# A change to a kernel

A Trainium2 kernel in Tile for eight cores. Each change is traced through the code before it is run; then its result is given, and at the end why.

## The inputs

From the reference program:

~~~python
kernel_name = 'mk_decoder_preln_d1_seqx_r4_6318ef'
~~~

The reference program's inputs, by name, type and shape, before any split over the cores:

~~~text
x: bfloat16 [8, 256, 512]
ctx_512: bfloat16 [8, 256, 128]
L0_attn_W_qkv: bfloat16 [512, 4096]
L0_attn_W_z: bfloat16 [512, 2048]
L0_attn_W_b: bfloat16 [512, 16]
L0_attn_W_a: bfloat16 [512, 16]
L0_attn_conv_w: bfloat16 [4096, 4]
L0_attn_dt_bias: bfloat16 [16]
L0_attn_A_log: bfloat16 [16]
L0_attn_norm_weight: bfloat16 [128]
L0_attn_W_out: bfloat16 [2048, 512]
L0_xattn_Wc: bfloat16 [512, 512]
L0_xattn_bc: bfloat16 [512]
L0_ffn_w_gate: bfloat16 [2048, 512]
L0_ffn_w_up: bfloat16 [2048, 512]
L0_ffn_w_down: bfloat16 [512, 2048]
~~~

## The kernel

This version passes the check below. Parts that the changes do not touch are left out, as marked.

~~~python
import math
import ml_dtypes
import numpy as np
import concourse.bass as bass
from concourse import mybir
F32 = mybir.dt.float32
BF = mybir.dt.bfloat16
I32 = mybir.dt.int32
I16 = mybir.dt.int16
ACTF = mybir.ActivationFunctionType
OP = mybir.AluOpType
X = mybir.AxisListType.X
ALL8 = ("core_a", "core_b", "hbm")
def input_shard_spec():
    return {
        "x": (ALL8, None, None),
        "ctx_512": (ALL8, None, None),
        "L0_ffn_w_gate": (ALL8, None),
        "L0_ffn_w_up": (ALL8, None),
        "L0_ffn_w_down": (None, ALL8),
    }
def _const_blob():
    parts, offs = [], {}
    def add(name, a):
        offs[name] = (sum(p.shape[1] for p in parts), a.shape[1])
        full = np.zeros((128, a.shape[1]), np.float32)
        full[: a.shape[0]] = a
        parts.append(full)
    r = np.arange(128)
    add("ident", np.eye(128))
    add("tri", (r[:, None] <= r[None, :]).astype(np.float32))
    add("istack", np.concatenate([np.eye(64), np.eye(64)], 0))
    j, i = r[:, None], r[None, :]
    neg = np.concatenate([np.where(j < i, 0.0, -1e6), np.where(j <= i, 0.0, -1e6)], 1)
    add("neg", neg)
    rr, cc = np.arange(64)[:, None], np.arange(64)[None, :]
    for s in (1, 2, 4, 8, 16, 32):
        off = (rr // (2 * s) == cc // (2 * s)) & (rr % (2 * s) >= s) & (cc % (2 * s) < s)
        m = (off | (rr == cc)).astype(np.float32)
        add(f"mz{s}", np.concatenate([m, m], 0))
        if s == 1:
            add("mu1", np.concatenate([m.T, m.T], 0))
    sel = np.zeros((48, 16, 128), np.float32)
    for h in range(16):
        sel[[h, 16 + h, 32 + h], h, :] = 1.0
    add("sel", sel.reshape(48, -1))
    blob = np.concatenate(parts, 1).astype(ml_dtypes.bfloat16)
    return blob, offs
def kernel(tc, ins, outs):
    nc = tc.nc
    v, act, pool_e, pe = nc.vector, nc.scalar, nc.gpsimd, nc.tensor
    blob, offs = _const_blob()
    cdram = nc.inline_tensor(blob, name="kconsts")
    PS = bass.MemoryType.PSUM
    import contextlib
    with contextlib.ExitStack() as es:
        es.enter_context(nc.allow_low_precision(reason="powers of two and a bf16 row max are exact"))
        pc = es.enter_context(tc.tile_pool(name="pc", bufs=1))
        pw = es.enter_context(tc.tile_pool(name="pw", bufs=2))
        p1cm = tc.tile_pool(name="p1", bufs=1)
        p1 = p1cm.__enter__()
        ps = es.enter_context(tc.tile_pool(name="ps", bufs=6, space=PS))
        def bank(dt=F32):
            return ps.tile([128, 512 if dt == F32 else 1024], dt, name="bank", tag="bank")
        def acc():
            return ps.tile([128, 512], F32, name="accb", tag="acc", bufs=2)
# ... lines 67 to 73 stand in the diff
        cw = pc.tile([128, 32, 4], BF, name="cw")
        nc.scalar.dma_start(out=cw[:], in_=ins["L0_attn_conv_w"].rearrange("(m p) j -> p m j", p=128))
        wab = pc.tile([128, 4, 32], BF, name="wab")
        nc.scalar.dma_start(out=wab[:, :, 0:16], in_=ins["L0_attn_W_a"].rearrange("(k p) h -> p k h", p=128))
        nc.scalar.dma_start(out=wab[:, :, 16:32], in_=ins["L0_attn_W_b"].rearrange("(k p) h -> p k h", p=128))
        dtb = pc.tile([128, 16], BF, name="dtb")
        nc.scalar.dma_start(out=dtb[:], in_=ins["L0_attn_dt_bias"][:].partition_broadcast(128))
        alog = pc.tile([128, 16], BF, name="alog")
        nc.scalar.dma_start(out=alog[:], in_=ins["L0_attn_A_log"][:].partition_broadcast(128))
        nw = pc.tile([128, 1], BF, name="nw")
        nc.scalar.dma_start(out=nw[:], in_=ins["L0_attn_norm_weight"][:].rearrange("(p o) -> p o", o=1))
        ctx_t = pc.tile([128, 2, 128], BF, name="ctx_t")
# ... lines 86 to 103 stand in the diff
        wo_r = ins["L0_attn_W_out"].rearrange("(k p) n -> p k n", p=128)
        for n in range(4):
            nc.sync.dma_start(out=wo[:, n * 4 : n * 4 + 4, :], in_=wo_r[:, n * 4 : n * 4 + 4, :])
        ident = C("ident")
        eps = pc.tile([128, 4], F32, name="eps")
        pool_e.memset(eps[:, 0:1], 1e-5)
        pool_e.memset(eps[:, 1:2], 1e-6)
        pool_e.memset(eps[:, 2:3], 1e-6)
        mhalf = pc.tile([128, 4], F32, name="mhalf")
        pool_e.memset(mhalf[:], -0.5)
        onesb = pc.tile([128, 128], BF, name="onesb")
        pool_e.memset(onesb[:], 1.0)
        onesf = pc.tile([128, 128], F32, name="onesf")
        pool_e.memset(onesf[:], 1.0)
        trif = pc.tile([128, 128], F32, name="trif")
# ... lines 119 to 126 stand in the diff
            mv = pw.tile([128, 2], F32, name="ln_mv")
            v.bn_aggr(out=mv[:], in_=st[:])
            rs = pw.tile([128, 1], F32, name="ln_rs")
            pool_e.tensor_tensor(out=rs[:], in0=mv[:, 1:2], in1=eps[:, 0:1], op=OP.add)
            pool_e.tensor_tensor(out=rs[:], in0=rs[:], in1=mhalf[:, 0:1], op=OP.pow)
            v.tensor_scalar(out=dst, in0=src, scalar1=mv[:, 0:1], scalar2=rs[:, 0:1], op0=OP.subtract, op1=OP.mult)
        def transpose4(dst, src, copy=None):
            b = bank(BF)
            for k in range(4):
                pe.transpose(b[:, k * 128 : (k + 1) * 128], src[:, k * 128 : (k + 1) * 128], ident)
            (copy or v.tensor_copy)(dst, b[:, 0:512].rearrange("p (k t) -> p k t", k=4))
        xnT = p1.tile([128, 4, 256], BF, name="xnT")
        for c in range(2):
            xn = pw.tile([128, 512], BF, name="xn")
            layernorm(xn[:], xin[:, c, :])
            transpose4(xnT[:, :, c * 128 : (c + 1) * 128], xn[:])
        ea = pc.tile([128, 16], F32, name="ea")
        act.activation(ea[:], alog[:], ACTF.Exp)
        gp = bank()
        for c in range(2):
            for k in range(4):
                pe.matmul(gp[:, c * 32 : c * 32 + 32], lhsT=xnT[:, k, c * 128 : (c + 1) * 128], rhs=wab[:, k, :], start=k == 0, stop=k == 3)
        gpv = gp[:, 0:64].rearrange("p (c n) -> p c n", c=2)
        spi = pc.tile([128, 2, 32], F32, name="spi")
        v.tensor_tensor(out=spi[:, :, 0:16], in0=gpv[:, :, 0:16], in1=dtb[:].unsqueeze(1).to_broadcast([128, 2, 16]), op=OP.add)
        v.tensor_scalar(out=spi[:, :, 16:32], in0=gpv[:, :, 16:32], scalar1=-1.0, scalar2=None, op0=OP.mult)
        spo = pc.tile([128, 2, 32], F32, name="spo")
        act.activation(spo[:], spi[:], ACTF.Softplus)
        gg = pc.tile([128, 2, 16], F32, name="gg")
        v.tensor_tensor(out=gg[:], in0=spo[:, :, 0:16], in1=ea[:].unsqueeze(1).to_broadcast([128, 2, 16]), op=OP.mult)
        v.tensor_scalar(out=gg[:], in0=gg[:], scalar1=-1.0, scalar2=-87.0, op0=OP.mult, op1=OP.max)
        beta = pc.tile([128, 2, 16], F32, name="beta")
        act.activation(beta[:], spi[:, :, 16:32], ACTF.Tanh, scale=-0.5)
        v.tensor_scalar(out=beta[:], in0=beta[:], scalar1=0.5, scalar2=0.5, op0=OP.mult, op1=OP.add)
        gcp = bank()
        gc = gcp[:, 0:32].rearrange("p (c h) -> p c h", c=2)
        pe.matmul(gc[:, 0, :], lhsT=trif[:], rhs=gg[:, 0, :], start=True, stop=True)
        pe.matmul(gc[:, 1, :], lhsT=onesf[:], rhs=gg[:, 0, :], start=True, stop=False)
        pe.matmul(gc[:, 1, :], lhsT=trif[:], rhs=gg[:, 1, :], start=False, stop=True)
        G = pc.tile([128, 2, 16], F32, name="G")
# ... lines 167 to 175 stand in the diff
            ev[0] += 1
            if ev[0] % 2:
# ... lines 178 to 235 stand in the diff
        def perhead(a):
            return lnr[:, :, a, :].unsqueeze(3).to_broadcast([128, 2, 8, 2])
        def hv(ap):
            return ap.rearrange("p c (g n) -> p c g n", n=2)
        bcol = pc.tile([128, 2, 16], F32, name="bcol")
        asum = pc.tile([128, 2, 2, 16], F32, name="asum")
        for c in range(2):
            lk = lnr[:, c, 0, :].unsqueeze(2).to_broadcast([128, 8, 2])
            lq = lnr[:, c, 1, :].unsqueeze(2).to_broadcast([128, 8, 2])
            def g2(ap):
                return ap.rearrange("p (g n) -> p g n", n=2)
            v.tensor_tensor(out=g2(bcol[:, c, :]), in0=lk, in1=g2(G[:, c, :]), op=OP.subtract)
            v.tensor_tensor(out=g2(asum[:, c, 0, :]), in0=lk, in1=g2(G[:, c, :]), op=OP.add)
            v.tensor_tensor(out=g2(asum[:, c, 1, :]), in0=lq, in1=g2(G[:, c, :]), op=OP.add)
        v.tensor_tensor(out=asum[:, :, 0, :], in0=asum[:, :, 0, :], in1=spo[:, :, 16:32], op=OP.subtract)
        v.tensor_scalar(out=asum[:, :, 1, :], in0=asum[:, :, 1, :], scalar1=math.log(128.0**-0.5), scalar2=None, op0=OP.add)
        asp = pc.tile([128, 4, 48], BF, name="asp")
        af = asum[:].rearrange("p c a h -> p (c a) h")
        v.tensor_copy(asp[:, :, 0:16], af)
        r1 = pc.tile([128, 4, 16], F32, name="r1")
        v.tensor_tensor(out=r1[:], in0=af, in1=asp[:, :, 0:16], op=OP.subtract)
        v.tensor_copy(asp[:, :, 16:32], r1[:])
        v.tensor_tensor(out=asp[:, :, 32:48], in0=r1[:], in1=asp[:, :, 16:32], op=OP.subtract)
        aT = pc.tile([48, 2, 256], BF, name="aT")
        b = bank(BF)
        for ca in range(4):
            pe.transpose(b[0:48, ca * 128 : (ca + 1) * 128], asp[:, ca, :], ident)
        for c in range(2):
            v.tensor_copy(aT[:, :, c * 128 : (c + 1) * 128], b[0:48, c * 256 : (c + 1) * 256].rearrange("p (a t) -> p a t", a=2))
# ... lines 265 to 304 stand in the diff
        for c in range(2):
            pe.transpose(b[:, c * 128 : (c + 1) * 128], ctx_t[:, c, :], ident)
        v.tensor_copy(ctxT[:], b[:, 0:256])
        kblk = pc.tile([128, 4, 4, 256], BF, name="kblk")
        pool_e.memset(kblk[:], 0.0)
        vE = pc.tile([128, 2, 4, 33], BF, name="vE")
        pool_e.memset(vE[:, :, :, 32:33], 1.0)
        for c in range(2):
            v.tensor_copy(vE[:, c, :, 0:32], ctx_t[:, c, :].rearrange("p (g d) -> p g d", g=4))
        for g in range(4):
            rep = pw.tile([128, 4, 32], BF, name="rep")
            v.tensor_copy(rep[:], ident[:, 32 * g : 32 * g + 32].unsqueeze(1).to_broadcast([128, 4, 32]))
            b = bank()
            pe.matmul(b[:, 0:256], lhsT=rep[:].rearrange("p a d -> p (a d)"), rhs=ctxT[:], start=True, stop=True)
            for q in range(4):
                v.tensor_copy(kblk[32 * q : 32 * q + 32, g, q, :], b[32 * q : 32 * q + 32, 0:256])
        wcT = pc.tile([128, 4, 512], BF, name="wcT")
        for k in range(4):
            transpose4(wcT[:, :, k * 128 : (k + 1) * 128], wc[:, k, :])
        p1cm.__exit__(None, None, None)
        p2 = es.enter_context(tc.tile_pool(name="p2", bufs=1, reuse_waits="tile"))
        pdcm = tc.tile_pool(name="pd", bufs=2, reuse_waits="tile")
        pd = pdcm.__enter__()
        wall = p2.tile([128, 8, 3072], BF, name="wall")
        groups = [list(range(8))]
        with tc.collective(replica_groups=groups, shared_outs=[wall[:]], sems=1) as cc:
            inc = cc.remote_dma_broadcast_einops(wall[:], wT[:], remote_sem=cc.sems[0], repeat="R p f -> S p R f")
            cc.wait_inc(cc.sems[0], 16, acquire=[wall[:]])
        td = p2.tile([128, 8, 2, 2, 128], BF, name="td")
        pool_e.memset(td[64:128, :, :, :, 0:64], 0.0)
        wacc = [acc(), acc()]
        H2 = (slice(0, 64), slice(64, 128))
        def delta_pair(g, lane):
            def T(shape, dt, name):
                if name in ("raw", "ex", "osq", "oss", "orl", "og", "ogT"):
                    return pd.tile(shape, dt, name=name, tag=name, bufs=2)
                return pd.tile(shape, dt, name=f"{name}_{lane}", tag=f"{name}_{lane}", bufs=2 if name in ("z", "xu") else 1)
            raw = T([128, 768], BF, "raw")
            b = bank()
            pe.matmul(b[:], lhsT=kq[:, g, 0, 0:128], rhs=kq[:, g, :, :], start=True, stop=True)
            act.activation(raw[:, 0:512], b[:], ACTF.Copy)
            yield
            b = bank()
            pe.matmul(b[:, 0:256], lhsT=kq[:, g, 0, 128:256], rhs=kq[:, g, :, 128:256], start=True, stop=True)
            v.tensor_copy(raw[:, 512:768], b[:, 0:256])
            w = T([128, 2, 768], BF, "w")
            ex = T([128, 2, 768], BF, "ex")
            for n in range(2):
                h = 2 * g + n
                yield
                e0 = bank()
                pe.matmul(e0[:], lhsT=sel(h), rhs=aT[:], start=True, stop=True)
                pe.matmul(e0[:].rearrange("p (a i) -> p a i", a=2)[:, :, 0:128], lhsT=ident, rhs=C("neg").rearrange("p (a i) -> p a i", a=2), start=False, stop=True, skip_group_check=True)
                act.activation(ex[:, n, 0:512], e0[:], ACTF.Exp, bias=bcol[:, 0, h : h + 1])
                yield
                e1 = bank()
                pe.matmul(e1[:, 0:256], lhsT=sel(h), rhs=aT[:, :, 128:256], start=True, stop=False)
                pe.matmul(e1[:, 0:256], lhsT=ident, rhs=C("neg"), start=False, stop=True)
                act.activation(ex[:, n, 512:768], e1[:, 0:256], ACTF.Exp, bias=bcol[:, 1, h : h + 1])
                v.tensor_tensor(out=w[:, n, :], in0=ex[:, n, :], in1=raw[:], op=OP.mult)
            bm = T([128, 2, 2, 64], BF, "bm")
            for hf in range(2):
                for c in range(2):
                    pool_e.tensor_tensor(
                        out=bm[H2[hf], :, c, :],
                        in0=C("istack")[H2[hf]].unsqueeze(1).to_broadcast([64, 2, 64]),
                        in1=w[H2[hf], :, c * 512 + hf * 64 : c * 512 + hf * 64 + 64],
                        op=OP.subtract,
                    )
            bmf = bm[:].rearrange("p n c i -> p (n c) i")
            def mask(name):
                return C(name).unsqueeze(1).to_broadcast([128, 4, 64])
            u0 = T([128, 4, 64], BF, "u0")
            pool_e.tensor_tensor(out=u0[:], in0=bmf, in1=mask("mu1"), op=OP.mult)
            Xc, Uc = None, u0[:]
            for s in (1, 2, 4, 8, 16, 32):
                yield
                b = bank()
                zp = b[:, 0:256].rearrange("p (q i) -> p q i", q=4)
                for q in range(4):
                    for hf in range(2):
                        rhs = C("istack")[H2[hf]] if s == 1 else Xc[H2[hf], q, :]
                        pe.matmul(zp[H2[hf], q, :], lhsT=bmf[H2[hf], q, :], rhs=rhs, start=True, stop=True)
                z = T([128, 4, 64], BF, "z")
                v.tensor_tensor(out=z[:], in0=zp, in1=mask(f"mz{s}"), op=OP.mult)
# ... lines 390 to 393 left out
                b = bank()
                xp = b[:].rearrange("p (q a i) -> p q a i", q=4, a=2)
                for q in range(4):
                    for hf in range(2):
                        pe.matmul(xp[H2[hf], q, 0, :], lhsT=Uc[H2[hf], q, :], rhs=z[H2[hf], q, :], start=True, stop=True)
                        pe.matmul(xp[H2[hf], q, 1, :], lhsT=z[H2[hf], q, :], rhs=Uc[H2[hf], q, :], start=True, stop=True)
                xu = T([128, 4, 2, 64], BF, "xu")
                act.activation(xu[:], xp, ACTF.Copy)
                Xc, Uc = xu[:, :, 0, :], xu[:, :, 1, :]
            t4 = td[:, g].rearrange("p n c i -> p (n c) i")
            v.tensor_copy(t4[0:64, :, 0:64], Uc[0:64])
            v.tensor_copy(t4[64:128, :, 64:128], Uc[64:128])
            yield
            b = bank()
            zp = b[:, 0:256].rearrange("p (q i) -> p q i", q=4)
            for q in range(4):
                n, c = divmod(q, 2)
                pe.matmul(zp[64:128, q, :], lhsT=w[0:64, n, c * 512 + 64 : c * 512 + 128], rhs=Xc[0:64, q, :], start=True, stop=True)
            z21 = T([128, 4, 64], BF, "z21")
            act.activation(z21[64:128], zp[64:128], ACTF.Copy, scale=-1.0)
            yield
            b = bank()
            up = b[:, 0:256].rearrange("p (q i) -> p q i", q=4)
            for q in range(4):
                pe.matmul(up[0:64, q, :], lhsT=z21[64:128, q, :], rhs=Uc[64:128, q, :], start=True, stop=True)
            act.activation(t4[0:64, :, 64:128], up[0:64], ACTF.Copy)
            yield
            b = bank()
            for n in range(2):
                pe.matmul(b[:, n * 128 : (n + 1) * 128], lhsT=td[:, g, n, 0, :], rhs=vs[:, 0, 2 * g + n, :], start=True, stop=True)
            v0 = T([128, 2, 128], BF, "v0")
            act.activation(v0[:], b[:, 0:256].rearrange("p (n d) -> p n d", n=2), ACTF.Copy)
            yield
            b = bank()
            for n in range(2):
                pe.matmul(b[:, n * 128 : (n + 1) * 128], lhsT=w[:, n, 128:256], rhs=v0[:, n, :], start=True, stop=True)
            rr = T([128, 2, 128], BF, "rr")
            v.tensor_tensor(out=rr[:], in0=vs[:, 1, 2 * g : 2 * g + 2, :], in1=b[:, 0:256].rearrange("p (n d) -> p n d", n=2), op=OP.subtract)
            yield
            b = bank()
            for n in range(2):
                pe.matmul(b[:, n * 128 : (n + 1) * 128], lhsT=td[:, g, n, 1, :], rhs=rr[:, n, :], start=True, stop=True)
            v1 = T([128, 2, 128], BF, "v1")
            act.activation(v1[:], b[:, 0:256].rearrange("p (n d) -> p n d", n=2), ACTF.Copy)
            yield
            ob = bank()
            o4 = ob[:].rearrange("p (c n d) -> p c n d", c=2, n=2)
            for n in range(2):
                pe.matmul(o4[:, 0, n, :], lhsT=w[:, n, 256:384], rhs=v0[:, n, :], start=True, stop=True)
                pe.matmul(o4[:, 1, n, :], lhsT=w[:, n, 384:512], rhs=v0[:, n, :], start=True, stop=False)
                pe.matmul(o4[:, 1, n, :], lhsT=w[:, n, 640:768], rhs=v1[:, n, :], start=False, stop=True)
            osq = T([128, 512], BF, "osq")
            act.activation(osq[:], ob[:], ACTF.Square)
            oss = T([128, 4], F32, "oss")
            v.tensor_reduce(out=oss[:], in_=osq[:].rearrange("p (q d) -> p q d", q=4), axis=X, op=OP.add)
            orl = T([128, 4], F32, "orl")
            pool_e.tensor_scalar(out=orl[:], in0=oss[:], scalar1=1.0 / 128, scalar2=1e-6, op0=OP.mult, op1=OP.add)
            pool_e.tensor_tensor(out=orl[:], in0=orl[:], in1=mhalf[:], op=OP.pow)
            og = T([128, 2, 2, 128], BF, "og")
            for c in range(2):
                for n in range(2):
                    h = 2 * g + n
                    v.scalar_tensor_tensor(out=og[:, c, n, :], in0=o4[:, c, n, :], scalar=orl[:, 2 * c + n : 2 * c + n + 1], in1=zs[:, c, h * 128 : (h + 1) * 128], op0=OP.mult, op1=OP.mult)
            yield
            b = bank(BF)
            for n in range(2):
                for c in range(2):
                    o = (n * 2 + c) * 128
                    pe.transpose(b[:, o : o + 128], og[:, c, n, :], ident)
            ogT = T([128, 2, 256], BF, "ogT")
            act.activation(ogT[:], b[:, 0:512].rearrange("p (n t) -> p n t", n=2), ACTF.Copy, scale=nwf[:, 0:1])
            for c in range(2):
                for n in range(2):
                    h = 2 * g + n
                    pe.matmul(wacc[c][:], lhsT=ogT[:, n, c * 128 : (c + 1) * 128], rhs=wo[:, h, :], start=h == 0, stop=h == 15)
        LANES = 4
        STAGGER = 6
        todo = list(range(8))
        live = []
        tick = 0
        while todo or live:
            if todo and len(live) < LANES and tick % STAGGER == 0:
                used = {l for _, l in live}
                lane = next(l for l in range(LANES) if l not in used)
                live.append((delta_pair(todo.pop(0), lane), lane))
            tick += 1
            for it in list(live):
                if next(it[0], "end") == "end":
                    live.remove(it)
        pdcm.__exit__(None, None, None)
# ... lines 484 to 540 stand in the diff
        for c in range(2):
            dacc = acc()
            for n in range(4):
                gb, ub = bank(), bank()
                for k in range(4):
                    pe.matmul(gb[:], lhsT=xqT[:, k, c * 128 : (c + 1) * 128], rhs=wall[:, 2 * n : 2 * n + 2, k * 256 : (k + 1) * 256], start=k == 0, stop=k == 3)
                for k in range(4):
                    pe.matmul(ub[:], lhsT=xqT[:, k, c * 128 : (c + 1) * 128], rhs=wall[:, 2 * n : 2 * n + 2, 1024 + k * 256 : 1024 + (k + 1) * 256], start=k == 0, stop=k == 3)
                sg = pf.tile([128, 512], BF, name="sg")
                act.activation(sg[:], gb[:], ACTF.Silu)
# ... lines 551 to 557 stand in the diff
                    ic = n * 4 + k
                    pe.matmul(dacc[:], lhsT=iqT[:, k, :], rhs=wall[:, ic // 2, 2048 + (ic % 2) * 512 : 2048 + (ic % 2) * 512 + 512], start=ic == 0, stop=ic == 15)
            v.tensor_tensor(out=mine[:, c, :], in0=dacc[:], in1=x3[:, c, :], op=OP.add)
            with tc.collective(replica_groups=groups, shared_outs=[every[c][:]], sems=1) as cc:
                cc.remote_dma_broadcast_einops(every[c][:], mine[:, c, :], remote_sem=cc.sems[0], repeat="R p f -> S p R f")
                cc.wait_inc(cc.sems[0], 16, acquire=[every[c][:]])
            nc.sync.dma_start(out=outs[0].rearrange("r (c p) f -> c p r f", c=2)[c], in_=every[c][:])
~~~

## The check

Each version is built for the chip and then run in the instruction-level simulator with its race detector on. The run must end, and the outputs must be finite and agree with the reference within bounds. A version can fail by a data race, a semaphore race, a deadlock, NaN or inf, wrong values, a read of memory that it has not written, or a refusal by the build. The simulator fills memory that was never written with NaN and refuses most reads of bytes that still belong to an earlier tile. Tile gives a tile its slot at its first write; tiles of one tag take their slots in the order in which the code first writes them, while other ready work may be reordered; a deadlock over slots is found when the kernel is built. The race detector takes semaphore waits and drains, with what follows from them, as order. Queue order serves between TensorE's matmuls and transposes, except in the row-tile case below; on another engine it does not order a compute instruction's write after an earlier compute instruction's read, whatever the distance. It also counts as data races, when nothing orders them, two engines on one PSUM bank and 32-partition quadrant, reads included; two matmuls from different row tiles of one tiling mode into one bank and quadrant; and two Pool instructions in which different Q7 cores both read or both write the same 16 partitions, the cores being counted from each operand's start partition. A wait on an engine's compute instruction covers its earlier compute instructions. Most reads of SBUF or PSUM bytes last written under another tensor's name are refused, padding included.

## Change 1, to the kernel above

~~~diff
--- before.py
+++ after.py
@@ -67,7 +67,7 @@
         xin = pc.tile([128, 2, 512], BF, name="xin")
         nc.sync.dma_start(out=xin[:], in_=ins["x"][0].rearrange("(c p) d -> p c d", p=128))
         cst = pc.tile([128, blob.shape[1]], BF, name="cst")
-        nc.scalar.dma_start(out=cst[:], in_=cdram[:, :])
+        nc.scalar.dma_start(out=cst[:, 0:256], in_=cdram[:, 0:256])
         def C(name):
             o, w = offs[name]
             return cst[:, o : o + w]
@@ -86,18 +86,21 @@
         nc.scalar.dma_start(out=ctx_t[:], in_=ins["ctx_512"][0].rearrange("(c p) d -> p c d", p=128))
         bc = pc.tile([1, 512], BF, name="bc")
         nc.scalar.dma_start(out=bc[:], in_=ins["L0_xattn_bc"][:].rearrange("(o d) -> o d", o=1))
+        nc.scalar.dma_start(out=cst[:, 256:], in_=cdram[:, 256:])
         wq_r = ins["L0_attn_W_qkv"].rearrange("(k p) n -> p k n", p=128)
         wqkv = p1.tile([128, 4, 4096], BF, name="wqkv")
-        for n in (2, 0, 3, 1, 4, 5, 6, 7):
+        for n in (2, 0, 3, 1):
+            nc.sync.dma_start(out=wqkv[:, :, n * 512 : (n + 1) * 512], in_=wq_r[:, :, n * 512 : (n + 1) * 512])
+        wff = p1.tile([128, 3072], BF, name="wff")
+        nc.sync.dma_start(out=wff[:, 0:1024].rearrange("p (a h) -> p a h", a=2), in_=ins["L0_ffn_w_gate"].rearrange("(a p) h -> p a h", p=128))
+        nc.sync.dma_start(out=wff[:, 1024:2048].rearrange("p (a h) -> p a h", a=2), in_=ins["L0_ffn_w_up"].rearrange("(a p) h -> p a h", p=128))
+        nc.sync.dma_start(out=wff[:, 2048:3072].rearrange("p (a h) -> p a h", a=4), in_=ins["L0_ffn_w_down"].rearrange("(a p) h -> p a h", p=128))
+        for n in (4, 5, 6, 7):
             nc.sync.dma_start(out=wqkv[:, :, n * 512 : (n + 1) * 512], in_=wq_r[:, :, n * 512 : (n + 1) * 512])
         wz = p1.tile([128, 4, 2048], BF, name="wz")
         wz_r = ins["L0_attn_W_z"].rearrange("(k p) n -> p k n", p=128)
         for n in range(4):
             nc.sync.dma_start(out=wz[:, :, n * 512 : (n + 1) * 512], in_=wz_r[:, :, n * 512 : (n + 1) * 512])
-        wff = p1.tile([128, 3072], BF, name="wff")
-        nc.sync.dma_start(out=wff[:, 0:1024].rearrange("p (a h) -> p a h", a=2), in_=ins["L0_ffn_w_gate"].rearrange("(a p) h -> p a h", p=128))
-        nc.sync.dma_start(out=wff[:, 1024:2048].rearrange("p (a h) -> p a h", a=2), in_=ins["L0_ffn_w_up"].rearrange("(a p) h -> p a h", p=128))
-        nc.sync.dma_start(out=wff[:, 2048:3072].rearrange("p (a h) -> p a h", a=4), in_=ins["L0_ffn_w_down"].rearrange("(a p) h -> p a h", p=128))
         wc = p1.tile([128, 4, 512], BF, name="wc")
         nc.sync.dma_start(out=wc[:], in_=ins["L0_xattn_Wc"].rearrange("(k p) n -> p k n", p=128))
         wo = pc.tile([128, 16, 512], BF, name="wo")
@@ -119,8 +122,6 @@
         pool_e.tensor_copy(trif[:], C("tri"))
         nwf = pc.tile([128, 1], F32, name="nwf")
         pool_e.tensor_copy(nwf[:], nw[:])
-        cwf = pc.tile([128, 32, 4], F32, name="cwf")
-        v.tensor_copy(cwf[:], cw[:])
         def layernorm(dst, src):
             st = pw.tile([128, 6], F32, name="ln_st")
             v.bn_stats(out=st[:], in_=src)
@@ -167,9 +168,9 @@
         v.tensor_copy(G[:], gc)
         mixed = p1.tile([128, 32, 260], BF, name="mixed")
         pool_e.memset(mixed[:, :, 0:4], 0.0)
-        dg = {}
         kq = pc.tile([128, 8, 2, 256], BF, name="kq")
         vs = pc.tile([128, 2, 16, 128], BF, name="vs")
+        zs = pc.tile([128, 2, 2048], BF, name="zs")
         ssp = acc()
         ev = [0]
         def evac(dst, src):
@@ -178,58 +179,69 @@
                 v.tensor_copy(dst, src)
             else:
                 act.activation(dst, src, ACTF.Copy)
-        def diag(m):
-            dg[m] = p1.tile([128, 4, 128], BF, name="dg", bufs=12)
-            for j in range(4):
-                v.tensor_scalar(out=dg[m][:, j, :], in0=ident, scalar1=cwf[:, m, j : j + 1], scalar2=None, op0=OP.mult)
-        def proj(ms):
-            b = bank()
-            for n, m in enumerate(ms):
+        def blocks(i):
+            return (8 + i, i) if i < 8 else (2 * i, 2 * i + 1)
+        dgs, sqs = {}, {}
+        def diag(i):
+            dgs[i] = p1.tile([128, 2, 4, 128], BF, name="dg", bufs=6)
+            for n, m in enumerate(blocks(i)):
+                pool_e.affine_select(
+                    out=dgs[i][:, n], in_=cw[:, m, :].unsqueeze(2).to_broadcast([128, 4, 128]), pattern=[[0, 4], [-1, 128]],
+                    compare_op=OP.is_equal, fill=0.0, base=0, channel_multiplier=1,
+                )
+        def proj(i):
+            b = bank()
+            for n, m in enumerate(blocks(i)):
                 for k in range(4):
                     pe.matmul(b[:, n * 256 : (n + 1) * 256], lhsT=wqkv[:, k, m * 128 : (m + 1) * 128], rhs=xnT[:, k, :], start=k == 0, stop=k == 3)
-            if ms[1] == ms[0] + 1:
-                evac(mixed[:, ms[0] : ms[0] + 2, 4:260], b[:].rearrange("p (m t) -> p m t", m=2))
-            else:
-                evac(mixed[:, ms[0], 4:260], b[:, 0:256])
-                evac(mixed[:, ms[1], 4:260], b[:, 256:512])
-        for g in range(8):
-            diag(8 + g)
-            diag(g)
-            proj((8 + g, g))
-            b = bank()
-            for n, m in enumerate((8 + g, g)):
-                for j in range(4):
-                    pe.matmul(b[:, n * 256 : (n + 1) * 256], lhsT=dg[m][:, j, :], rhs=mixed[:, m, 1 + j : 257 + j], start=j == 0, stop=j == 3)
-            act.activation(kq[:, g, :, :], b[:].rearrange("p (a t) -> p a t", a=2), ACTF.Silu)
-            sq = pw.tile([128, 2, 256], BF, name="sq")
-            pool_e.tensor_tensor(out=sq[:], in0=kq[:, g, :, :], in1=kq[:, g, :, :], op=OP.mult)
-            for c in range(2):
-                for a in range(2):
-                    col = c * 16 + a * 8 + g
-                    pe.matmul(ssp[:, col : col + 1], lhsT=sq[:, a, c * 128 : (c + 1) * 128], rhs=onesb[:, 0:1], start=True, stop=True)
-        for q in range(8):
-            diag(16 + 2 * q)
-            diag(17 + 2 * q)
-            proj((16 + 2 * q, 17 + 2 * q))
-            b = bank()
+            evac(mixed[:, 2 * i : 2 * i + 2, 4:260], b[:].rearrange("p (m t) -> p m t", m=2))
+        def conv(i):
+            b = bank()
+            dg = dgs[i]
+            if i < 8:
+                for n in range(2):
+                    for j in range(4):
+                        pe.matmul(b[:, n * 256 : (n + 1) * 256], lhsT=dg[:, n, j, :], rhs=mixed[:, 2 * i + n, 1 + j : 257 + j], start=j == 0, stop=j == 3)
+                act.activation(kq[:, i, :, :], b[:].rearrange("p (a t) -> p a t", a=2), ACTF.Silu)
+                sqs[i] = pw.tile([128, 2, 256], BF, name="sq", bufs=4)
+                v.tensor_tensor(out=sqs[i][:], in0=kq[:, i, :, :], in1=kq[:, i, :, :], op=OP.mult)
+                return
+            q = i - 8
             for c in range(2):
                 for n in range(2):
-                    m = 16 + 2 * q + n
                     o = (c * 2 + n) * 128
                     for j in range(4):
-                        pe.matmul(b[:, o : o + 128], lhsT=mixed[:, m, c * 128 + 1 + j : c * 128 + 129 + j], rhs=dg[m][:, j, :], start=j == 0, stop=j == 3)
+                        pe.matmul(b[:, o : o + 128], lhsT=mixed[:, 2 * i + n, c * 128 + 1 + j : c * 128 + 129 + j], rhs=dg[:, n, j, :], start=j == 0, stop=j == 3)
             act.activation(vs[:, :, 2 * q : 2 * q + 2, :], b[:].rearrange("p (c n d) -> p c n d", c=2, n=2), ACTF.Silu)
             for c in range(2):
                 for n in range(2):
                     h = 2 * q + n
                     v.tensor_scalar(out=vs[:, c, h, :], in0=vs[:, c, h, :], scalar1=beta[:, c, h : h + 1], scalar2=None, op0=OP.mult)
-        zs = pc.tile([128, 2, 2048], BF, name="zs")
-        for n in range(4):
+        def sumsq(i):
             for c in range(2):
-                b = bank()
-                for k in range(4):
-                    pe.matmul(b[:], lhsT=xnT[:, k, c * 128 : (c + 1) * 128], rhs=wz[:, k, n * 512 : (n + 1) * 512], start=k == 0, stop=k == 3)
-                act.activation(zs[:, c, n * 512 : (n + 1) * 512], b[:], ACTF.Silu)
+                for a in range(2):
+                    col = c * 16 + a * 8 + i
+                    pe.matmul(ssp[:, col : col + 1], lhsT=sqs[i][:, a, c * 128 : (c + 1) * 128], rhs=onesb[:, 0:1], start=True, stop=True)
+        def zproj(n, c):
+            b = bank()
+            for k in range(4):
+                pe.matmul(b[:], lhsT=xnT[:, k, c * 128 : (c + 1) * 128], rhs=wz[:, k, n * 512 : (n + 1) * 512], start=k == 0, stop=k == 3)
+            act.activation(zs[:, c, n * 512 : (n + 1) * 512], b[:], ACTF.Silu)
+        with tc.manual_schedule(engines={mybir.EngineType.PE}):
+            for i in range(3):
+                diag(i)
+            for t in range(19):
+                if t + 3 < 16:
+                    diag(t + 3)
+                if t < 16:
+                    proj(t)
+                if 2 <= t < 18:
+                    conv(t - 2)
+                if 5 <= t < 13:
+                    sumsq(t - 5)
+            for n in range(4):
+                for c in range(2):
+                    zproj(n, c)
         lnr = pc.tile([128, 2, 2, 8], F32, name="lnr")
         act.activation(lnr[:], ssp[:, 0:32].rearrange("p (c a g) -> p c a g", c=2, a=2), ACTF.Ln, bias=eps[:, 1:2])
         v.tensor_scalar(out=lnr[:], in0=lnr[:], scalar1=-0.5, scalar2=None, op0=OP.mult)
@@ -265,40 +277,50 @@
         def sel(h, k=48):
             o, _ = offs["sel"]
             return cst[0:k, o + h * 128 : o + (h + 1) * 128]
-        def quantize(dst, x, n, magic, clip, wk, heavy, light):
+        def quantize(dst, x, n, magic, clip, wk, perm=False):
             nb = n // 32
             def blk(ap):
+                if perm:
+                    return ap.rearrange("p (r e b) -> p r e b", r=2, e=32)
                 return ap.rearrange("p (b e) -> p b e", e=32)
             am = wk.tile([128, nb], F32, name="q_am", tag=f"q_am{n}")
-            v.tensor_reduce(out=am[:], in_=blk(x), axis=X, op=OP.max, apply_absolute_value=True)
+            rx = x.rearrange("p (r e b) -> p r b e", r=2, e=32) if perm else blk(x)
+            v.tensor_reduce(out=am[:].rearrange("p (r b) -> p r b", r=2) if perm else am[:], in_=rx, axis=X, op=OP.max, apply_absolute_value=True)
             v.tensor_scalar(out=am[:].bitcast(I32), in0=am[:].bitcast(I32), scalar1=0x7F800000, scalar2=None, op0=OP.bitwise_and)
             sc = wk.tile([128, 2, nb], BF, name="q_sc", tag=f"q_sc{n}")
             v.tensor_scalar(out=sc[:, 0, :], in0=am[:], scalar1=2.0**-120, scalar2=0.25, op0=OP.max, op1=OP.mult)
             v.reciprocal(sc[:, 1, :], sc[:, 0, :])
             def sb(i):
+                if perm:
+                    return sc[:, i, :].rearrange("p (r b) -> p r b", r=2).unsqueeze(2).to_broadcast([128, 2, 32, nb // 2])
                 return sc[:, i, :].unsqueeze(2).to_broadcast([128, nb, 32])
             y = wk.tile([128, n], BF, name="q_y", tag=f"q_y{n}")
-            heavy.tensor_tensor(out=blk(y[:]), in0=blk(x), in1=sb(1), op=OP.mult)
+            v.tensor_tensor(out=blk(y[:]), in0=blk(x), in1=sb(1), op=OP.mult)
             m = wk.tile([128, n], BF, name="q_m", tag=f"q_m{n}")
             v.tensor_scalar(out=m[:].bitcast(I16), in0=y[:].bitcast(I16), scalar1=0x7F80, scalar2=None, op0=OP.bitwise_and)
             v.tensor_scalar(out=m[:], in0=m[:], scalar1=1.0, scalar2=magic, op0=OP.max, op1=OP.mult)
             v.tensor_scalar(out=y[:], in0=y[:], scalar1=clip, scalar2=-clip, op0=OP.min, op1=OP.max)
-            t = wk.tile([128, n], F32, name="q_t", tag=f"q_t{n}")
-            heavy.tensor_tensor(out=t[:], in0=m[:], in1=y[:], op=OP.add)
-            light.tensor_tensor(out=y[:], in0=t[:], in1=m[:], op=OP.subtract)
-            light.tensor_tensor(out=blk(dst), in0=blk(y[:]), in1=sb(0), op=OP.mult)
+            v.tensor_tensor(out=y[:], in0=y[:], in1=m[:], op=OP.add)
+            v.tensor_tensor(out=y[:], in0=y[:], in1=m[:], op=OP.subtract)
+            v.tensor_tensor(out=blk(dst), in0=blk(y[:]), in1=sb(0), op=OP.mult)
         wT = pc.tile([128, 3072], BF, name="wT")
         for part in range(3):
             sl = slice(part * 1024, (part + 1) * 1024)
-            quantize(wff[:, sl], wff[:, sl], 1024, 1.5 * 2.0**22, 6.0, p1, pool_e, pool_e)
+            quantize(wff[:, sl], wff[:, sl], 1024, 96.0, 6.0, p1)
         for part in range(2):
             for a in range(2):
-                dst = wT[:, part * 1024 : (part + 1) * 1024].rearrange("p (k a i) -> p k a i", k=4, a=2)[:, :, a, :]
-                transpose4(dst, wff[:, part * 1024 + a * 512 : part * 1024 + (a + 1) * 512])
+                b = bank(BF)
+                src = wff[:, part * 1024 + a * 512 : part * 1024 + (a + 1) * 512]
+                for k in range(4):
+                    pe.transpose(b[:, k * 128 : (k + 1) * 128], src[:, k * 128 : (k + 1) * 128], ident)
+                dst = wT[:, part * 1024 : (part + 1) * 1024].rearrange("p (k e b) -> p k b e", k=4, e=32)
+                for k in range(4):
+                    v.tensor_copy(dst[:, k, a * 4 : a * 4 + 4, :], b[:, k * 128 : (k + 1) * 128].rearrange("p (b e) -> p b e", b=4))
         for hf in range(2):
             b = bank(BF)
             for a in range(4):
-                pe.transpose(b[:, a * 128 : (a + 1) * 128], wff[:, 2048 + a * 256 + hf * 128 : 2048 + a * 256 + hf * 128 + 128], ident)
+                src = wff[:, 2048 + a * 256 : 2048 + (a + 1) * 256].rearrange("p (b e) -> p e b", e=32)[:, hf * 16 : hf * 16 + 16, :]
+                pe.transpose(b[:, a * 128 : (a + 1) * 128], src, ident)
             v.tensor_copy(wT[:, 2048 + hf * 512 : 2048 + (hf + 1) * 512], b[:, 0:512])
         ctxT = pc.tile([128, 256], BF, name="ctxT")
         b = bank(BF)
@@ -484,57 +506,59 @@
         pf = es.enter_context(tc.tile_pool(name="pf", bufs=2, reuse_waits="tile"))
         x2 = p2.tile([128, 2, 512], F32, name="x2")
         qT = p2.tile([128, 4, 256], BF, name="qT")
+        negm = p2.tile([128, 2, 16], BF, name="negm")
+        mT = p2.tile([16, 256], BF, name="mT")
+        ao = p2.tile([128, 2, 16, 32], BF, name="ao")
+        aoT = p2.tile([128, 4, 256], BF, name="aoT")
+        x3 = x2
+        xqT = p2.tile([128, 4, 256], BF, name="xqT")
         for c in range(2):
             v.tensor_tensor(out=x2[:, c, :], in0=wacc[c][:], in1=xin[:, c, :], op=OP.add)
             xn = pw.tile([128, 512], BF, name="xn")
             layernorm(xn[:], x2[:, c, :])
             transpose4(qT[:, :, c * 128 : (c + 1) * 128], xn[:])
-        negm = p2.tile([128, 2, 16], BF, name="negm")
-        mT = p2.tile([16, 256], BF, name="mT")
-        for c in range(2):
+        for c in range(2):
+            cs = slice(c * 128, (c + 1) * 128)
             for g in range(4):
                 for hp in range(2):
                     b = bank()
-                    pe.matmul(b[:], lhsT=qT[:, g, c * 128 : (c + 1) * 128], rhs=kblk[:, g, 2 * hp : 2 * hp + 2, :], start=True, stop=True)
+                    pe.matmul(b[:], lhsT=qT[:, g, cs], rhs=kblk[:, g, 2 * hp : 2 * hp + 2, :], start=True, stop=True)
                     hh = g * 4 + 2 * hp
                     v.tensor_reduce(out=negm[:, c, hh : hh + 2], in_=b[:].rearrange("p (q t) -> p q t", q=2), axis=X, op=OP.max, negate=True)
             b = bank(BF)
             pe.transpose(b[0:16, 0:128], negm[:, c, :], ident)
-            v.tensor_copy(mT[:, c * 128 : (c + 1) * 128], b[0:16, 0:128])
-        ao = p2.tile([128, 2, 16, 32], BF, name="ao")
-        for half in range(2):
-            av = [acc(), acc()]
-            for hh in range(8):
-                h = half * 8 + hh
-                g, q = divmod(h, 4)
-                b = bank()
-                for t in range(2):
-                    pe.matmul(b[:, t * 256 : (t + 1) * 256], lhsT=kblk[:, g, q, t * 128 : (t + 1) * 128], rhs=qT[:, g, :], start=True, stop=False)
-                    pe.matmul(b[:, t * 256 : (t + 1) * 256], lhsT=sel(h, 16), rhs=mT[:], start=False, stop=True)
-                pT = pf.tile([128, 2, 256], BF, name="pT")
-                act.activation(pT[:], b[:].rearrange("p (a t) -> p a t", a=2), ACTF.Exp, scale=1.0 / math.sqrt(32.0))
-                for c in range(2):
-                    for t in range(2):
-                        pe.matmul(av[c][:, hh * 33 : hh * 33 + 33], lhsT=pT[:, t, c * 128 : (c + 1) * 128], rhs=vE[:, t, g, :], start=t == 0, stop=t == 1)
-            for c in range(2):
-                a3 = av[c][:, 0:264].rearrange("p (h d) -> p h d", h=8)
+            v.tensor_copy(mT[:, cs], b[0:16, 0:128])
+            for half in range(2):
+                av = acc()
+                for hh in range(0, 8, 2):
+                    b = bank()
+                    b4 = b[:].rearrange("p (n t s) -> p n t s", n=2, t=2)
+                    for n in range(2):
+                        h = half * 8 + hh + n
+                        g, q = divmod(h, 4)
+                        for t in range(2):
+                            pe.matmul(b4[:, n, t, :], lhsT=kblk[:, g, q, t * 128 : (t + 1) * 128], rhs=qT[:, g, cs], start=True, stop=False)
+                            pe.matmul(b4[:, n, t, :], lhsT=sel(h, 16), rhs=mT[:, cs], start=False, stop=True)
+                    pT = pf.tile([128, 2, 2, 128], BF, name="pT", bufs=3)
+                    act.activation(pT[:], b4, ACTF.Exp, scale=1.0 / math.sqrt(32.0))
+                    for n in range(2):
+                        g = (half * 8 + hh + n) // 4
+                        for t in range(2):
+                            pe.matmul(av[:, (hh + n) * 33 : (hh + n) * 33 + 33], lhsT=pT[:, n, t, :], rhs=vE[:, t, g, :], start=t == 0, stop=t == 1)
+                a3 = av[:, 0:264].rearrange("p (h d) -> p h d", h=8)
                 rec = pf.tile([128, 8, 1], F32, name="rec")
                 v.reciprocal(rec[:], a3[:, :, 32:33])
                 v.tensor_tensor(out=ao[:, c, half * 8 : half * 8 + 8, :], in0=a3[:, :, 0:32], in1=rec[:].to_broadcast([128, 8, 32]), op=OP.mult)
-        aoT = p2.tile([128, 4, 256], BF, name="aoT")
-        x3 = x2
-        xqT = p2.tile([128, 4, 256], BF, name="xqT")
-        for c in range(2):
-            transpose4(aoT[:, :, c * 128 : (c + 1) * 128], ao[:, c].rearrange("p h d -> p (h d)"))
+            transpose4(aoT[:, :, cs], ao[:, c].rearrange("p h d -> p (h d)"))
             b = bank()
             for k in range(4):
-                pe.matmul(b[:], lhsT=aoT[:, k, c * 128 : (c + 1) * 128], rhs=wcT[:, k, :], start=k == 0, stop=False)
+                pe.matmul(b[:], lhsT=aoT[:, k, cs], rhs=wcT[:, k, :], start=k == 0, stop=False)
             pe.matmul(b[:], lhsT=onesb[0:1, :], rhs=bc[:], start=False, stop=True)
             v.tensor_tensor(out=x3[:, c, :], in0=b[:], in1=x2[:, c, :], op=OP.add)
             xn = pw.tile([128, 512], BF, name="xn")
             layernorm(xn[:], x3[:, c, :])
             xq = pf.tile([128, 512], BF, name="xq")
-            quantize(xq[:], xn[:], 512, 1.5 * 2.0**20, 7.5, pf, v, v)
+            quantize(xq[:], xn[:], 512, 24.0, 7.5, pf)
             transpose4(xqT[:, :, c * 128 : (c + 1) * 128], xq[:])
         mine = p2.tile([128, 2, 512], BF, name="mine")
         every = [pc.tile([128, 8, 512], BF, name=f"every{c}", tag=t) for c, t in enumerate(("vs", "zs"))]
@@ -551,7 +575,7 @@
                 it = pf.tile([128, 512], BF, name="it")
                 v.tensor_tensor(out=it[:], in0=sg[:], in1=ub[:], op=OP.mult)
                 iq = pf.tile([128, 512], BF, name="iq")
-                quantize(iq[:], it[:], 512, 1.5 * 2.0**20, 7.5, pf, v, v)
+                quantize(iq[:], it[:], 512, 24.0, 7.5, pf, perm=True)
                 iqT = pf.tile([128, 4, 128], BF, name="iqT")
                 transpose4(iqT[:], iq[:], lambda d, s: act.activation(d, s, ACTF.Copy))
                 for k in range(4):
~~~

### Trace

1. Hunks in order.
 - `cst` load split: columns 0:256, then `cst[:, 256:]` after `bc`.
 - The `wff` loads move between `wqkv` chunks; no new tile.
 - `cwf` is removed.
 - `zs` is created earlier; `dg = {}` goes.
 - Projection and convolution become a pipeline of `diag`, `proj`, `conv`, `sumsq`, `zproj` under `tc.manual_schedule(engines={mybir.EngineType.PE})`. Tag `dg` has 6 slots, `sq` 4, and `mixed` is indexed by 2i+n.
 - `quantize` works in bf16 with magics 96 and 24, gains `perm`, loses `t`, and runs all on Vector.
 - `wT` is packed in (e b) hidden order, and the down transpose takes a 3-D input.
 - Attention loops over c outside; `pT` has 3 slots, with one `acc` per half.
 - The FFN calls `quantize(..., perm=True)`.

2. `cst` split. `ident` is 0:128 and `tri` 128:256, so the first DMA covers what the transposes and `trif` need. The total width is 128+128+64+256+6·64+64+2048 = 3072, and the second DMA writes 256:3072. `istack`, `neg`, masks and `sel` are written by it under the name `cst`, and Tile makes readers wait. Closed.

3. Do the diagonals equal the old ones? `affine_select` evaluates p − col (channel_multiplier 1, pattern −1, base 0), keeps `cw[p, m, j]` where it is zero, and fills 0 elsewhere. That is ident·cw[j]. Input and output are SBUF bf16, both starting at partition 0, so Pool touches no PSUM and each core keeps its own partitions. `cw` comes from its DMA. No printed reader of `cwf` remains, except that lines 390 to 393 are unprinted; they belong to the delta chain.

4. Slots of `dg`. Before the loop, 0,1,2 are written; t=0 adds 3, t=1 adds 4, t=2 adds 5, which makes six live. At t=2 `conv(0)` reads dg 0. At t=3 `diag(6)` takes slot 0 after that read, which comes earlier in PE order. Middle, t=10: `diag(13)` needs dg 7, read by `conv(7)` at t=9. Last diag, t=12: `diag(15)` needs dg 9, read at t=11. No cycle. Size is 6·2048 = 12288, as with 12·1024.

5. Slots of `sq`. `conv(i)` writes at t=i+2; `sumsq(i)` reads at t=i+5. At t=5 `conv(3)` fills the fourth slot, then `sumsq(0)` runs. At t=6 `conv(4)` wants slot 0, already read earlier in PE order. Last: `sumsq(7)` at t=12, with sq 7 written at t=9. The Python dictionary holds every index before use. Closed.

6. Does the pipeline read the right blocks? i=0 gives blocks (8, 0): `mixed` rows 0,1; `kq[:,0,0]` is key and `[:,0,1]` query, as before. i=8 gives (16,17), rows 16,17; i=15 gives (30,31). Columns 0:4 come from the Pool memset, 4:260 from `evac`, and taps read 1+j to 257+j, ending at 260. Each `proj` bank is evacuated whole, and `conv` comes two trips later. Banks number 6 plus 2 accumulators, 8 in all. Within a bank each group starts after the previous one finished, so a start clearing the bank's bits loses nothing, by the Trainium skill's PSUM page.

7. Bytes in the delta phase. pc rounds to about 75296 and pw to 6848 (`sq` 4096, `xn` 2048, `rep` 512, the rest small). p2: 49152+8192+4096+5·2048+576 = 72256. pd: shared 15488, lanes 4·9216 = 36864. The sum is 206752 against about 208 KiB (per the SBUF page), about 6,000 spare, with lines 390 to 393 uncounted. The change itself adds 2048−512 = 1536. The p1 phase shrinks by `t`'s 4096. No overflow is shown.

8. Does bf16 rounding match? Old: fp32 ulp at 1.5·2^22·2^e is 2^(e−1). New: bf16 at 96·2^e has exponent 6+e and ulp 2^(6+e−7) = 2^(e−1). For 24: 2^(4−7) = 2^−3, and 1.5·2^20 in fp32 gives 2^−3. Sums stay in the binade: 96 minus 6 is 90, above 64; 24 minus 7.5 is 16.5, above 16. With e=2 and 96, 384±6 lies in 256..512. Addition in fp32 of an 8-bit y and m is exact where it matters, so only one rounding occurs, at the bf16 write. The subtraction is exact, and in-place `y` is elementwise. Equal values.

9. Permutation. Gate row h = a·128+b'·32+e lands at `dst[:, k, a*4+b', e]`, position e·8+b with b=a·4+b'; so local hidden b·32+e sits at e·8+b. `gb` columns are (r, e, b) with r the core within the pair. `quantize` reduces over e for each (r, b), which is the old 32-block. The scale view [128,2,1→32,8] matches `blk` [128,2,32,8]; three free dims, as in `perhead`.

10. Down weights. Transposed chunk k of `iq` covers core 2n+k//2 and e from (k%2)·16 for 16, b for 8, partition (e−16hf)·8+b. The weight slice "p e b"[:, hf*16:hf*16+16, :] gives the same order, and `ic // 2`, `ic % 2` choose the same core and half. Quantizing `wff` happens before, in natural order. Values agree.

11. Is the 3-D transpose input legal? `src` is [128,16,8], steps 1 and 32, 128 elements, partition from dim 0. The SBUF page allows later dims as element steps along the partition. Whether the builder's `transpose` insists on a 2-D input is not shown. The output is 128 contiguous bf16 columns, an even count in a bf16 bank, so pairs fall on aligned words. No printed line fails; a residual risk.

12. Attention. For c=0, `mT[:, 0:128]` is written before the `sel(h,16)` matmuls read `mT[:, cs]`; c=1 takes the other half. `b4` fills 2·2·128 = 512 columns, one bank, and each group finishes before the next starts. `av` columns (hh+n)·33 reach 264 and t=0,1 are adjacent, so accumulation holds. `wacc` is read by both `x2` writes before `av` needs its slots; two accumulators rotate behind `reciprocal` and the multiply. `pT` has three slots, freed by the `av` matmuls. `x3 = x2` updates elementwise. Tags `vs` and `zs` still pass to `every` after their last reads.

13. No step produced a fault. The riskiest new access is the strided `src` of the down transpose; its order is closed by the matching (e b) layout of `iq`, its acceptance by the element-step rule only. Second is the `dg` ring, closed by `conv(t-2)` preceding the next `diag`. The forecast is a pass, with a build refusal as the main alternative.

Verdict before the run: it passes the check (chance of passing: 75 in 100).

### Result

The version was refused by the build.

~~~text
AssertionError: matmul: the stationary operand (lhsT) lowers to [[3072, 128], [1, 16], [32, 8]], which must be a [K, M] pattern with exactly one free dimension (got 3 dims including the partition dim); slice or rearrange lhsT so its free dims merge (the compiler back end: "RHS AP can only have one free dimension")
~~~

## Trying a fix

The message refuses a stationary operand `[[3072, 128], [1, 16], [32, 8]]`. That is `src` of the down transposes: 3072 is the row of `wff`, `[1, 16]` the 16 values of e, `[32, 8]` the 8 of b. Change 1's new slice of `"p (b e) -> p e b"` makes it, and `pe.transpose` takes it as lhsT. Step 32 cannot merge with 16 steps of 1, so two free dimensions remain where one is allowed. Step 11 left this open. The repair here is to keep (e b) hidden order, which `iqT` and the gate and up weights share, yet give one free dimension. After the transpose the order lies on partitions, so the reordering belongs before it: one Vector copy into a p1 tile. Every other printed lhsT or transpose input has one mergeable free dimension.

~~~diff
--- before.py
+++ after.py
@@ -317,8 +317,10 @@
                 for k in range(4):
                     v.tensor_copy(dst[:, k, a * 4 : a * 4 + 4, :], b[:, k * 128 : (k + 1) * 128].rearrange("p (b e) -> p b e", b=4))
+        wdp = p1.tile([128, 1024], BF, name="wdp")
+        v.tensor_copy(wdp[:].rearrange("p (a e b) -> p a b e", a=4, e=32), wff[:, 2048:3072].rearrange("p (a b e) -> p a b e", a=4, e=32))
         for hf in range(2):
             b = bank(BF)
             for a in range(4):
-                src = wff[:, 2048 + a * 256 : 2048 + (a + 1) * 256].rearrange("p (b e) -> p e b", e=32)[:, hf * 16 : hf * 16 + 16, :]
+                src = wdp[:, a * 256 + hf * 128 : a * 256 + hf * 128 + 128]
                 pe.transpose(b[:, a * 128 : (a + 1) * 128], src, ident)
             v.tensor_copy(wT[:, 2048 + hf * 512 : 2048 + (hf + 1) * 512], b[:, 0:512])
~~~

Each `src` becomes 128 adjacent columns with position e·8+b, so the stationary operand has one free dimension and the values keep their order. The copy has three free dimensions on each side, as other printed accesses have. `wdp` adds 2048 bytes to p1, less than the 4096 that `t` gave up there. The remaining risk is a later fault in the `affine_select` diagonals, the manually scheduled pipeline or the left-out delta lines. A pass is likelier than not. Chance of passing: 77 in 100.

The patched version passed the check.

The run confirms that the refusal is gone and that the check, values included, passes; the patched version was not run on a chip. The patch cures the fault: `src` is now a slice of adjacent columns of `wdp`, while the (e b) hidden order that change 1 introduced stays. It costs one extra Vector copy and a 2048-byte tile in p1. No other printed place needs mending.

## Why change 1 failed

The deciding rule comes from the message, which attributes it to the compiler back end: the stationary operand may have exactly one free dimension. `pe.transpose` makes its data that operand. Two free dims merge only when the outer step equals the inner step times the inner count; here that would be 32·8 = 256, and the outer step is 1. Before the change the line took 128 adjacent columns of `wff`, one dimension of step 1.

On a chip. The build refuses this version, so no program exists and nothing reaches a chip.

The trace in hindsight. Step 11 went wrong. It found the operand and gave its steps 1 and 32 as [128,16,8], but ended with "No printed line fails; a residual risk". It leaned on the SBUF page's element steps, which concern where the later dims of any operand lead and not how many of them a stationary operand may have. The test left undone was whether the two free dims merge into one. The kernel gave a hint: `rep[:].rearrange("p a d -> p (a d)")` is merged by hand before it serves as `lhsT`.

Step 13 named this access as the riskiest but closed its acceptance "by the element-step rule only", and so forecast a pass. The layout match of step 10 holds: the patched version keeps that order and passes.

To carry over. When a change passes a rearranged view as `lhsT` or as the input of `pe.transpose`, write out its [step, count] pairs and check that the free dims merge into one; a permuted view such as "p (b e) -> p e b" does not.
